# A change to a kernel

A Trainium2 kernel in Tile for eight cores. Each change is traced through the code before it is run; then its result is given, and at the end why.

## The inputs

From the reference program:

~~~python
kernel_name = 'mk_decoder_postln_d1_seqx_r4_27f9b8'
~~~

The reference program's inputs, by name, type and shape, before any split over the cores:

~~~text
x: bfloat16 [2, 1024, 256]
ctx_1024: bfloat16 [2, 77, 256]
L0_attn_Wq: bfloat16 [256, 1024]
L0_attn_Wk: bfloat16 [256, 1024]
L0_attn_Wv: bfloat16 [256, 1024]
L0_attn_Wo: bfloat16 [1024, 256]
L0_attn_bo: bfloat16 [256]
L0_xattn_w_q: bfloat16 [256, 1024]
L0_xattn_w_k: bfloat16 [256, 1024]
L0_xattn_w_v: bfloat16 [256, 1024]
L0_xattn_w_o: bfloat16 [1024, 256]
L0_ffn_w_r: bfloat16 [256, 1]
L0_ffn_b_r: bfloat16 [1]
L0_ffn_W1: bfloat16 [256, 1024]
L0_ffn_b1: bfloat16 [1024]
L0_ffn_W2: bfloat16 [1024, 256]
L0_ffn_b2: bfloat16 [256]
~~~

## The kernel

This version passes the check below. Parts that the changes do not touch are left out, as marked.

~~~python
import numpy as np
from concourse import mybir
import concourse.bass as bass
from concourse.masks import make_identity
AF = mybir.ActivationFunctionType
ALU = mybir.AluOpType
ET = mybir.EngineType
BF = mybir.dt.bfloat16
F32 = mybir.dt.float32
F16 = mybir.dt.float16
GROUPS = [list(range(8))]
AX = ("core_a", "core_b", "hbm")
EPS = 1e-5
def input_shard_spec():
    return {
        "L0_attn_Wq": (None, AX),
        "L0_attn_Wk": (None, AX),
        "L0_attn_Wv": (None, AX),
        "L0_xattn_w_k": (None, AX),
        "L0_xattn_w_v": (None, AX),
    }
def _rope_tables(dtype):
    d = np.arange(128) % 64
    freq = 1.0 / 10000.0 ** ((d // 2) * 2 / 64.0)
    ang = freq[:, None] * np.arange(1024)[None, :]
    cos = np.cos(ang)
    sin = np.sin(ang) * np.where(d % 2 == 0, -1.0, 1.0)[:, None]
    t = np.stack([cos.reshape(128, 4, 256), sin.reshape(128, 4, 256)], axis=2)
    return np.ascontiguousarray(t.astype(dtype))
class _Op:
    def __init__(self, engines, deps, fn, take=None, free=(), at=0.0, wait=None):
        self.engines = engines
        self.deps = [d for d in deps if d is not None]
        self.fn, self.take, self.free, self.at = fn, take, free, at
        self.users, self.rank, self.start, self.end, self.eng, self.slot = [], 0.0, None, None, None, None
        self.wait = wait
_LATENCY = {"P": 0.2, "A": 0.2, "D": 0.14, "G": 0.1, "X": 0.0}
class _Plan:
    def __init__(self, slots):
        self.ops, self.slots = [], dict(slots)
    def add(self, engines, deps, fn, **kw):
        op = _Op(engines, deps, fn, **kw)
        self.ops.append(op)
        return op
# ... lines 45 to 50 left out
        todo, free_at, now = list(self.ops), {}, 0.0
# ... lines 52 to 86 left out
        return sorted(self.ops, key=lambda o: o.start)
def kernel(tc, ins, outs):
    nc = tc.nc
    out = outs[0]
    x, ctx = ins["x"], ins["ctx_1024"]
# ... lines 92 to 102 left out
    ):
        def ld(shape, src, name, dt=BF, eng=None):
            t = cp.tile(shape, dt, name=name)
            (eng or nc.sync).dma_start(out=t[:], in_=src)
            return t
        def ld_row(n, src, name):
            t = cp.tile([128, n], BF, name=name)
            nc.gpsimd.memset(t[:], 0.0)
            nc.sync.dma_start(out=t[0:1, :], in_=src[:].unsqueeze(0))
            return t
        def mm(o, l, r, start=True, stop=True, **k):
            nc.tensor.matmul(o, lhsT=l, rhs=r, start=start, stop=stop, **k)
        def mtile(shape, dt=F32):
            return psM.tile(shape, dt, name="m", tag="m")
        def otile(shape, dt=F32):
            return psO.tile(shape, dt, name="o", tag="o")
        def stile(shape, dt=F32):
            return psS.tile(shape, dt, name="s", tag="s")
        def lt(shape, dt, name, b):
            return cp.tile(shape, dt, name=f"{name}_{b}")
        warm = cp.tile([128, 512], BF, name="warm")
        nc.vector.memset(warm[:], 0.0)
        ones = cp.tile([128, 128], BF, name="ones")
        nc.gpsimd.memset(ones[:], 1.0)
        idb = cp.tile([128, 128], BF, name="idb")
        nc.gpsimd.affine_select(out=idb[:], in_=ones[:], pattern=[[1, 128]], compare_op=ALU.is_equal,
                                fill=0.0, base=0, channel_multiplier=-1)
        mhalf = cp.tile([128, 1], F32, name="mhalf")
        nc.vector.memset(mhalf[:], -0.5)
        idf = cp.tile([128, 128], F32, name="idf")
        make_identity(nc, idf[:])
        vaug = []
        for b in range(2):
            t = cp.tile([128, 8, 2, 65], BF, name=f"vaug{b}")
            nc.gpsimd.memset(t[:, :, :, 64:65], 1.0)
            vaug.append(t)
        vme = cp.tile([77, 2, 2, 65], BF, name="vme")
        nc.gpsimd.memset(vme[:, :, :, 64:65], 1.0)
        xt = cp.tile([128, 8, 256], BF, name="xt")
        def ldx(h):
            nc.sync.dma_start(
                out=xt[:, 4 * h:4 * h + 4, :],
                in_=x[0, 512 * h:512 * h + 512, :].rearrange("(n p) c -> p n c", p=128))
        def cols(name):
            return ins[name].rearrange("(c p) n -> p c n", p=128)
        ldx(0)
        wk = ld([128, 2, 128], cols("L0_attn_Wk"), "wk", eng=nc.scalar)
        wq = ld([128, 2, 128], cols("L0_attn_Wq"), "wq", eng=nc.scalar)
        xo = cp.tile([128, 2, 256], BF, name="xo")
        nc.sync.dma_start(out=xo[:], in_=x[:, bass.ds(pid * 128, 128), :].rearrange("b p c -> p b c"))
        rope0 = ld([128, 2, 2, 256], rope_d[:, 0:2], "rope0", F16)
        ldx(1)
        wv = ld([128, 2, 128], cols("L0_attn_Wv"), "wv")
        rope1 = ld([128, 2, 2, 256], rope_d[:, 2:4], "rope1", F16)
        rope = [rope0, rope1]
        ctx_t = ld([77, 2, 256], ctx.rearrange("b s c -> s b c"), "ctx_t")
        wk2 = ld([128, 2, 128], cols("L0_xattn_w_k"), "wk2")
        wv2 = ld([128, 2, 128], cols("L0_xattn_w_v"), "wv2")
        wo = ld([128, 8, 256], cols("L0_attn_Wo"), "wo")
        bor = ld_row(256, ins["L0_attn_bo"], "bor")
        wq2 = ld([128, 2, 1024], cols("L0_xattn_w_q"), "wq2")
        wo2 = cp.tile([128, 8, 256], BF, name="wo2")
        wr_bc = ld([128, 256], ins["L0_ffn_w_r"].rearrange("d o -> (d o)").partition_broadcast(128), "wr_bc")
        br_bc = ld([128, 1], ins["L0_ffn_b_r"][:].partition_broadcast(128), "br_bc")
        b1r = ld_row(1024, ins["L0_ffn_b1"], "b1r")
        b2r = ld_row(256, ins["L0_ffn_b2"], "b2r")
        w1 = cp.tile([128, 2, 1024], BF, name="w1")
        w2 = cp.tile([128, 8, 256], BF, name="w2")
        xT = [cp.tile([128, 8, 2, 128], BF, name=f"xT{b}") for b in range(2)]
        QT = [cp.tile([128, 1024], F16, name=f"QT{b}") for b in range(2)]
        KT = [cp.tile([128, 1024], F16, name=f"KT{b}") for b in range(2)]
        OT = [cp.tile([128, 8, 128], BF, name=f"OT{b}") for b in range(2)]
        AT = [cp.tile([128, 8, 128], BF, name=f"AT{b}") for b in range(2)]
        chk = cp.tile([128, 66], F32, name="chk")
        rl = chk[:, 0:64].rearrange("p (b s) -> p b s", b=2)
        kT2 = cp.tile([128, 8, 2, 77], BF, name="kT2")
        kT2f = cp.tile([128, 8, 2, 77], F32, name="kT2f")
        v2aug = cp.tile([77, 8, 2, 2, 65], BF, name="v2aug")
        wall = [cp.tile([128, 8, 2], F32, name=f"wall{b}") for b in range(2)]
        og = [cp.tile([128, 8, 256], BF, name=f"og{b}") for b in range(2)]
        wks = cp.tile([128, 2, 128], BF, name="wks")
        wqs = cp.tile([128, 2, 128], BF, name="wqs")
        def swap_pairs(w, t):
            a = w[:].rearrange("p c (i two) -> p c i two", two=2)
            d = t[:].rearrange("p c (i two) -> p c i two", two=2)
            nc.vector.tensor_copy(d[:, :, :, 0], a[:, :, :, 1])
            nc.vector.tensor_copy(d[:, :, :, 1], a[:, :, :, 0])
        def dummy(n, src=None, cols=512):
            w = otile([128, 512])
            for _ in range(n):
                mm(w[:, 0:cols], warm[:, 0:128], warm[:, 0:cols] if src is None else src)
        plan = _Plan({"s": 2, "o": 2, "m": 2})
        now = {"plan": plan, "cc": None, "sems": [], "safe": False}
        cell = {}
        def add(*a, **k):
            return now["plan"].add(*a, **k)
        def psum(op, shape, dt=F32):
            return {"s": stile, "o": otile, "m": mtile}[op.slot](shape, dt)
        def at(t):
            return add({"X": 0.0}, [], lambda op: None, at=t)
        def copy(eng, o, i):
            (nc.scalar.copy if eng == "A" else nc.vector.tensor_copy)(o, i)
        def evac(cols):
            return {"A": 0.05 + 0.00084 * cols, "D": 0.06 + 0.00106 * cols}
        x_in = [at(3.25), at(5.6)]
        w_in = {"wk": at(3.2), "wq": at(3.7), "xo": at(4.0), "rope0": at(4.9), "wv": at(6.0), "rope1": at(6.8),
                "ctx": at(7.1), "wk2": at(7.5), "wv2": at(7.9), "wo": at(11.2), "wq2": at(12.8),
                "small": at(13.8)}
        def exchange(dst, src, **pat):
            sem = now["sems"].pop(0)
            inc = now["cc"].remote_dma_broadcast_einops(dst[:], src[:], remote_sem=sem, **pat)
            now["cc"].wait_inc(sem, inc, acquire=[dst[:]])
        def collective(dst, src, deps, us, **pat):
            trig = add({"G": 0.05}, deps, lambda op: exchange(dst, src, **pat))
            return add({"X": us}, [trig], lambda op: None)
        xT_op = {}
        for h in range(2):
            for q in range(2):
                def tr(op, h=h, q=q):
                    pt = cell["xT", h, q] = psum(op, [128, 2, 2, 128], BF)
                    for n in range(2):
                        for c in range(2):
                            nc.tensor.transpose(pt[:, n, c, :], xt[:, 4 * h + 2 * q + n, 128 * c:128 * c + 128], idb[:])
                def ev(op, h=h, q=q):
                    copy(op.eng, xT[0][:, 4 * h + 2 * q:4 * h + 2 * q + 2], cell["xT", h, q][:])
                a = add({"P": 0.27}, [x_in[h]], tr, take=["m"])
                xT_op[0, 2 * h + q] = add({"A": 0.48, "D": 0.34}, [a], ev, free=[a])
        xs = cp.tile([128, 2, 128], BF, name="xs")
        def tr(op):
            pt = cell["xs"] = psum(op, [128, 2, 128], BF)
            for c in range(2):
                nc.tensor.transpose(pt[:, c, :], xo[:, 1, 128 * c:128 * c + 128], idb[:])
        a = add({"P": 0.13}, [w_in["xo"]], tr, take=["o"])
        e = add({"A": 0.27, "D": 0.2}, [a], lambda op: copy(op.eng, xs[:], cell["xs"][:]), free=[a])
        e = collective(xT[1], xs, [e], 2.6, repeat="R p c t -> S p R c t")
        for q in range(4):
            xT_op[1, q] = e
        swap = {"k": add({"D": 0.27}, [w_in["wk"]], lambda op: swap_pairs(wk, wks)),
                "q": add({"D": 0.27}, [w_in["wq"]], lambda op: swap_pairs(wq, wqs))}
        proj_op, v_op, half_op = {}, {}, {}
        def project(q, which, early):
            w, ws, dst = (wk, wks, KT[0]) if which == "k" else (wq, wqs, QT[0])
            st = {}
            def mul(op):
                p = st["p"] = psum(op, [128, 2, 256])
                for k, ww in enumerate((w, ws)):
                    for c in range(2):
                        mm(p[:, k, :], ww[:, c, :], xT[0][:, 2 * q:2 * q + 2, c, :], c == 0, c == 1)
            def half(op):
                a = wp.tile([128, 2, 256], F16, name="qs")
                nc.scalar.copy(a[:], st["p"][:])
                st["p"] = a
            def rot(op):
                t = st["t"] = wp.tile([128, 2, 256], F16, name="t")
                nc.vector.tensor_tensor(out=t[:], in0=st["p"][:], in1=rope[q // 2][:, q % 2], op=ALU.mult)
            def tot(op):
                t = st["t"]
                nc.vector.tensor_tensor(out=dst[:, 256 * q:256 * q + 256], in0=t[:, 0, :], in1=t[:, 1, :], op=ALU.add)
# ... lines 261 to 265 left out
        def project_swap(q, which):
            w, dst = (wk, KT[1]) if which == "k" else (wq, QT[1])
            st = {}
            def mul(op):
                p = st["p"] = psum(op, [128, 256])
                for c in range(2):
                    mm(p[:], w[:, c, :], xT[1][:, 2 * q:2 * q + 2, c, :], c == 0, c == 1)
            def half(op):
                qq = st["qq"] = pp.tile([128, 2, 256], F16, name="qq")
                copy(op.eng, qq[:, 0, :], st["p"][:])
                v = qq[:].rearrange("(i two) k f -> i two k f", two=2)
                nc.sync.dma_start(out=v[:, 0, 1, :], in_=v[:, 1, 0, :])
                nc.sync.dma_start(out=v[:, 1, 1, :], in_=v[:, 0, 0, :])
            def rot(op):
                t = st["t"] = wp.tile([128, 2, 256], F16, name="t1")
                nc.vector.tensor_tensor(out=t[:], in0=st["qq"][:], in1=rope[q // 2][:, q % 2], op=ALU.mult)
            def tot(op):
                t = st["t"]
                (nc.vector if op.eng == "D" else nc.gpsimd).tensor_tensor(
                    out=dst[:, 256 * q:256 * q + 256], in0=t[:, 0, :], in1=t[:, 1, :], op=ALU.add)
            a = add({"P": 0.27}, [xT_op[1, q]], mul, take=["m"])
            e = half_op["last"] = add({"D": 0.33}, [a], half, free=[a])
            e = add({"X": 2.4}, [e], lambda op: None)
            e = add({"D": 0.335}, [e], rot)
            proj_op[1, q, which] = add({"G": 0.62}, [e], tot)
        def project_v(b, h):
            ns = slice(4 * h, 4 * h + 4)
            st = {}
            def mul(op):
                pv = st["p"] = psum(op, [128, 512])
                for n in range(4):
                    for c in range(2):
                        mm(pv[:, 128 * n:128 * n + 128], xT[b][:, 4 * h + n, c, :], wv[:, c, :], c == 0, c == 1)
            def ev(op):
                copy(op.eng, vaug[b][:, ns, :, 0:64], st["p"][:].rearrange("p (n h d) -> p n h d", n=4, h=2))
            a = add({"P": 0.53}, [xT_op[b, 2 * h], xT_op[b, 2 * h + 1], w_in["wv"]], mul, take=["m"])
            v_op[b, h] = add({"A": 0.478, "D": 0.602}, [a], ev, free=[a])
        for q, w, early in ((0, "k", 1), (0, "q", 1), (1, "q", 1), (1, "k", 1)):
            project(q, w, early)
# ... lines 305 to 310 left out
        for h in range(2):
            project_v(1, h)
        e = half_op["last"]
        for t, name in ((wo2, "L0_xattn_w_o"), (w1, "L0_ffn_W1"), (w2, "L0_ffn_W2")):
            e = add({"X": 2.5}, [e], lambda op, t=t, name=name: nc.sync.dma_start(out=t[:], in_=cols(name)))
            w_in[{"L0_xattn_w_o": "wo2", "L0_ffn_W1": "w1", "L0_ffn_W2": "w2"}[name]] = e
        groups = []
        for b in range(2):
            seq = [(b, i, k) for i in range(8) for k in range(i + 1)]
            groups += [seq[g:g + 4] for g in range(0, 36, 4)]
        s_ops, pv_last, at_op, state, out_t, checked = [], None, {}, {}, {0: [], 1: []}, []
        for g, blocks in enumerate(groups):
            def scores(op, g=g, blocks=blocks):
                s_ps = cell["s", g] = stile([128, 2, 4, 128])
                for j, (b, i, k) in enumerate(blocks):
                    for h in range(2):
                        r = slice(64 * h, 64 * h + 64)
                        mm(s_ps[:, h, j, :], KT[b][r, 128 * k:128 * k + 128], QT[b][r, 128 * i:128 * i + 128])
            def soft(op, g=g):
                p_sb = cell["p", g] = pp.tile([128, 2, 4, 128], BF, name="p")
                nc.scalar.activation(p_sb[:], cell["s", g][:], AF.Exp, scale=0.125)
            need = {proj_op[b, i // 2, "q"] for b, i, k in blocks} | {proj_op[b, k // 2, "k"] for b, i, k in blocks}
            a = add({"P": 0.48}, sorted(need, key=plan.ops.index), scores, take=["s"])
            s_ops.append(a)
            e = add({"A": 0.91}, [a], soft, free=[a])
            masks = {}
            for j, (b, i, k) in enumerate(blocks):
                if i == k:
                    def mask(op, g=g, j=j):
                        p_sb = cell["p", g]
                        nc.gpsimd.affine_select(
                            out=p_sb[:, :, j, :], in_=p_sb[:, :, j, :], pattern=[[0, 2], [1, 128]],
                            compare_op=ALU.is_ge, fill=0.0, base=0, channel_multiplier=-1)
                    masks[j] = add({"G": 0.351}, [e], mask)
            for first in range(4):
                b, i, k = blocks[first]
                if first and (i, b) == (blocks[first - 1][1], blocks[first - 1][0]):
                    continue
                js = [j for j in range(first, 4) if blocks[j][1] == i and blocks[j][0] == b]
                def values(op, g=g, js=js, blocks=blocks):
                    for j in js:
                        b, i, k = blocks[j]
                        q = i % 2
                        if k == 0 and q == 0:
                            state["o"] = otile([128, 2, 2, 65])
                        o_ps = cell["o", b, i // 2] = state["o"]
                        for h in range(2):
                            mm(o_ps[:, q, h, :], cell["p", g][:, h, j, :], vaug[b][:, k, h, :],
                               k == 0 and q == 0 and h == 0, k == i, skip_group_check=True)
# ... lines 360 to 366 left out
                if blocks[js[-1]][2] == i and i % 2 == 1:
                    st = {}
                    def inv(op, b=b, i=i):
                        r = rl[:, b, 2 * i - 2:2 * i + 2].rearrange("p (q h) -> p q h", q=2)
                        nc.vector.reciprocal(r, cell["o", b, i // 2][:, :, :, 64])
                    def norm(op, b=b, i=i, st=st):
                        r = rl[:, b, 2 * i - 2:2 * i + 2].rearrange("p (q h) -> p q h", q=2)
                        st["on"] = wp.tile([128, 2, 2, 64], BF, name="on")
                        nc.vector.tensor_tensor(out=st["on"][:], in0=cell["o", b, i // 2][:, :, :, 0:64],
                                                in1=r.unsqueeze(3).to_broadcast([128, 2, 2, 64]), op=ALU.mult)
                    def tr(op, st=st):
                        ot = st["ot"] = psum(op, [128, 2, 128], BF)
                        for qq in range(2):
                            nc.tensor.transpose(ot[:, qq, :], st["on"][:, qq].rearrange("p h d -> p (h d)"), idb[:])
                    def ev(op, b=b, i=i, st=st):
                        copy(op.eng, OT[b][:, i - 1:i + 1, :], st["ot"][:])
# ... lines 383 to 389 left out
        cT = cp.tile([128, 2, 2, 77], BF, name="cT")
        kme = cp.tile([128, 2, 77], BF, name="kme")
        def ctx_t1(op):
            pt = cell["cT"] = psum(op, [128, 2, 2, 128], BF)
            for c in range(2):
                for b in range(2):
                    nc.tensor.transpose(pt[:, c, b, 0:77], ctx_t[:, b, 128 * c:128 * c + 128], idb[0:77, 0:77])
        def ctx_k1(op):
            p = cell["kme"] = psum(op, [128, 2, 77])
            for c in range(2):
                mm(p[:], wk2[:, c, :], cT[:, c], c == 0, c == 1)
        def ctx_v1(op):
            p = cell["vme"] = psum(op, [128, 2, 128])
            for b in range(2):
                for c in range(2):
                    mm(p[0:77, b, :], cT[:, c, b, :], wv2[:, c, :], c == 0, c == 1)
        a = add({"P": 0.2}, [w_in["ctx"]], ctx_t1, take=["m"])
        ct = add({"D": 0.23}, [a], lambda op: copy(op.eng, cT[:], cell["cT"][:, :, :, 0:77]), free=[a])
        a = add({"P": 0.16}, [ct, w_in["wk2"]], ctx_k1, take=["m"])
        e = add({"D": 0.23}, [a], lambda op: copy(op.eng, kme[:], cell["kme"][:]), free=[a])
        k2_op = collective(kT2, kme, [e], 2.2, repeat="R p b s -> S p R b s")
        a = add({"P": 0.27}, [ct, w_in["wv2"]], ctx_v1, take=["m"])
        e = add({"D": 0.33}, [a], lambda op: copy(
            op.eng, vme[:, :, :, 0:64], cell["vme"][0:77].rearrange("p b (h d) -> p b h d", h=2)), free=[a])
        v2_op = collective(v2aug, vme, [e], 2.2, repeat="R p b h d -> S p R b h d")
        TAGS = ["m", "s"]
        flag = cp.tile([1, 1], mybir.dt.int32, name="flag")
        xexp = {0: [], 1: []}
        gelu_set = {}
        def layer_norm(b, src, dep, name):
            st, mv, ve, rs = (lt([128, n], F32, f"{name}{k}", b) for k, n in enumerate((6, 2, 1, 1)))
            e = add({"D": 0.335}, [dep], lambda op: nc.vector.bn_stats(st[:], src()[:]))
            m = add({"D": 0.075}, [e], lambda op: nc.vector.bn_aggr(mv[:], st[:]))
            e = add({"D": 0.07}, [m], lambda op: nc.vector.tensor_scalar(
                out=ve[:], in0=mv[:, 1:2], scalar1=EPS, scalar2=None, op0=ALU.add))
            e = add({"G": 0.505}, [e], lambda op: nc.gpsimd.tensor_tensor(
                out=rs[:], in0=ve[:], in1=mhalf[:], op=ALU.pow))
            return e, mv[:, 0:1], rs[:]
        def normalized(o, src, mean, rstd):
            nc.vector.tensor_scalar(out=o[:], in0=src[:], scalar1=mean, scalar2=rstd, op0=ALU.subtract, op1=ALU.mult)
        def norm_and_transpose(b, key, dep, name, slot_op):
            hi, full, T = lt([128, 256], BF, name + "b", b), lt([128, 256], F32, name, b), lt([128, 2, 128], BF, name + "T", b)
            nmr = lt([128, 1], F32, name + "n", b)
            rs_op, mean, rstd = layer_norm(b, lambda: cell[key], dep, name + "s")
            h_op = add({"D": 0.452}, [rs_op], lambda op: normalized(hi, cell[key], mean, rstd))
            def tr(op):
                pt = cell[key, "T"] = psum(op, [128, 2, 128], BF)
                for c in range(2):
                    nc.tensor.transpose(pt[:, c, :], hi[:, 128 * c:128 * c + 128], idb[:])
            a = add({"P": 0.13}, [h_op], tr, take=TAGS)
            t_op = add({"A": 0.27, "D": 0.2}, [a], lambda op: copy(op.eng, T[:], cell[key, "T"][:]), free=[a])
            n_op = add({"D": 0.07}, [rs_op], lambda op: nc.vector.tensor_scalar(
                out=nmr[:], in0=mean, scalar1=rstd, scalar2=-1.0, op0=ALU.mult, op1=ALU.mult))
            f_op = add({"A": 0.46}, [n_op, h_op], lambda op: nc.scalar.activation(
                full[:], cell[key][:], AF.Identity, bias=nmr[:], scale=rstd), free=[slot_op])
            return hi, full, T, h_op, f_op, t_op
        def cross(b, x1b, x1T, x1T_op, x1lo, lo_op, o2T):
            q2 = lt([128, 8, 128], BF, "q2", b)
            on = lt([128, 16, 64], BF, "on2", b)
            onf = on[:].rearrange("p h d -> p (h d)")
            o2_op = []
            for f in range(2):
                st = {}
                def query(op, f=f, st=st):
                    pq = st["q"] = psum(op, [128, 4, 128])
                    for m in range(4):
                        for c in range(2):
                            mm(pq[:, m, :], wq2[:, c, 128 * (4 * f + m):128 * (4 * f + m) + 128], x1T[:, c, :], c == 0, c == 1)
                def qev(op, f=f, st=st):
                    copy(op.eng, q2[:, 4 * f:4 * f + 4, :], st["q"][:])
                a = add({"P": 0.53}, [x1T_op, w_in["wq2"]], query, take=TAGS)
                q_op = add(evac(512), [a], qev, free=[a])
                hs = []
                for h in range(2):
                    def score(op, f=f, h=h, st=st):
                        s = st["s", h] = psum(op, [128, 4, 128])
                        r = slice(64 * h, 64 * h + 64)
                        for m in range(4):
                            mm(s[0:77, m, :], kT2[r, 4 * f + m, b, :], q2[r, 4 * f + m, :])
                    def soft(op, f=f, h=h, st=st):
                        p2 = st["p", h] = lt([128, 4, 128], BF, f"p2{f}{h}", b)
                        nc.scalar.activation(p2[0:77], st["s", h][0:77], AF.Exp, scale=0.125)
                    def value(op, f=f, h=h, st=st):
                        o = st["o", h] = psum(op, [128, 4, 65])
                        for m in range(4):
                            mm(o[:, m, :], st["p", h][0:77, m, :], v2aug[:, 4 * f + m, b, h, :])
                    def inv(op, f=f, h=h, st=st):
                        nc.vector.reciprocal(rl[:, b, 16 + 8 * f + 4 * h:20 + 8 * f + 4 * h], st["o", h][:, :, 64])
                    def norm(op, f=f, h=h, st=st):
                        r = rl[:, b, 16 + 8 * f + 4 * h:20 + 8 * f + 4 * h]
                        ov = on[:, 8 * f:8 * f + 8, :].rearrange("p (m h) d -> p m h d", h=2)
                        nc.vector.tensor_tensor(out=ov[:, :, h, :], in0=st["o", h][:, :, 0:64],
                                                in1=r.unsqueeze(2).to_broadcast([128, 4, 64]), op=ALU.mult)
                    a = add({"P": 0.38}, [q_op, k2_op], score, take=TAGS)
                    e = add({"A": 0.478}, [a], soft, free=[a])
                    xexp[b].append(e)
                    a = add({"P": 0.16}, [e, v2_op], value, take=TAGS)
                    e = add({"D": 0.09}, [a], inv)
                    checked.append(e)
                    hs.append(add({"D": 0.335}, [e], norm, free=[a]))
                def tr(op, f=f, st=st):
                    pt = st["t"] = psum(op, [128, 4, 128], BF)
                    for m in range(4):
                        nc.tensor.transpose(pt[:, m, :], onf[:, 128 * (4 * f + m):128 * (4 * f + m) + 128], idb[:])
                def tev(op, f=f, st=st):
                    copy(op.eng, o2T[:, 4 * f:4 * f + 4, :], st["t"][:])
                a = add({"P": 0.27}, hs, tr, take=TAGS)
                o2_op.append(add({"A": 0.478, "D": 0.34}, [a], tev, free=[a]))
            return o2_op
        def softmax_rows(out_p, s, n, name):
            top = sp.tile([128, n], F32, name=name + "top")
            nc.vector.reduce_max(top[:], s, mybir.AxisListType.X)
            nc.vector.tensor_tensor(out=s, in0=s, in1=top[:].unsqueeze(2).to_broadcast(list(s.shape)), op=ALU.subtract)
            nc.scalar.activation(out_p, s, AF.Exp, scale=0.125)
        def cross_safe(b, x1b, x1T, x1T_op, x1lo, lo_op, o2T):
            def run(op):
# ... lines 506 to 508 left out
                x1loT = sp.tile([128, 2, 128], BF, name="x1loT")
                nc.vector.tensor_copy(x1loT[:], pt[:])
                q2 = sp.tile([128, 8, 128], F32, name="q2f")
                on = sp.tile([128, 16, 64], BF, name="on2")
                onf = on[:].rearrange("p h d -> p (h d)")
                for f in range(2):
# ... lines 515 to 521 left out
                    for h in range(2):
# ... lines 523 to 526 left out
                        sc = sp.tile([128, 4, 77], F32, name="xsc")
                        nc.vector.tensor_copy(sc[:], ps[:])
                        p2 = sp.tile([128, 4, 77], BF, name="xp")
# ... lines 530 to 533 left out
                        p2T = sp.tile([77, 4, 128], BF, name="xpT")
# ... lines 535 to 538 left out
                        rr = sp.tile([128, 4], F32, name="xr")
# ... lines 540 to 548 left out
        def attention_safe(b):
            fine = sp.tile([128, 4, 2, 256], F32, name="rope_fine")
            nc.sync.dma_start(out=fine[:], in_=rope_fine_d[:, :])
            qk = {}
            for name, w, ws in (("q", wq, wqs), ("k", wk, wks)):
                dst = qk[name] = sp.tile([128, 1024], F32, name=name + "T_fine")
                for q in range(4):
# ... lines 556 to 559 left out
                    t = sp.tile([128, 2, 256], F32, name="t_fine")
                    nc.vector.tensor_tensor(out=t[:], in0=p[:], in1=fine[:, q], op=ALU.mult)
                    nc.vector.tensor_tensor(out=dst[:, 256 * q:256 * q + 256], in0=t[:, 0, :], in1=t[:, 1, :], op=ALU.add)
            for i in range(8):
                n = 128 * (i + 1)
                on = sp.tile([128, 2, 64], BF, name="on_safe")
                for h in range(2):
# ... lines 567 to 570 left out
                    sc = sp.tile([128, 1, 1024], F32, name="sc")
# ... lines 572 to 575 left out
                    p = sp.tile([128, 1024], BF, name="p_safe")
# ... lines 577 to 580 left out
                    pT = sp.tile([128, 8, 128], BF, name="pT_safe")
# ... lines 582 to 585 left out
                    rr = sp.tile([128, 1], F32, name="r_safe")
# ... lines 587 to 592 left out
        def recompute():
# ... lines 594 to 597 left out
            kmef = sp.tile([128, 2, 77], F32, name="kmef")
# ... lines 599 to 610 left out
        def post(b):
            def wo_first(op):
                p = cell["wo", b] = psum(op, [128, 256])
                mm(p[:], idb[:], xo[:, b, :], True, False)
                mm(p[:], ones[:], bor[:], False, False)
                for r in range(3):
                    mm(p[:], AT[b][:, r, :], wo[:, r, :], False, False)
            def wo_rest(op):
                for r in range(3, 8):
                    mm(cell["wo", b][:], AT[b][:, r, :], wo[:, r, :], False, r == 7)
            p_op = add({"P": 0.66}, [at_op[b], w_in["wo"]], wo_first, take=TAGS)
            e = add({"P": 0.66}, [p_op], wo_rest)
            x1b, x1, x1T, x1b_op, x1_op, x1T_op = norm_and_transpose(b, ("wo", b), e, "x1", p_op)
            x1lo = lt([128, 256], BF, "x1lo", b)
            lo_op = add({"G": 0.62}, [x1_op], lambda op: nc.gpsimd.tensor_tensor(
                out=x1lo[:], in0=x1[:], in1=x1b[:], op=ALU.subtract))
            o2T = lt([128, 8, 128], BF, "o2T", b)
            o2_op = (cross_safe if now["safe"] else cross)(b, x1b, x1T, x1T_op, x1lo, lo_op, o2T)
            def wo2_first(op):
                p = cell["wo2", b] = psum(op, [128, 256])
                mm(p[:], idb[:], x1b[:], True, False)
                mm(p[:], idb[:], x1lo[:], False, False)
                for r in range(4):
                    mm(p[:], o2T[:, r, :], wo2[:, r, :], False, False)
            def wo2_rest(op):
                for r in range(4, 8):
                    mm(cell["wo2", b][:], o2T[:, r, :], wo2[:, r, :], False, r == 7)
            p_op = add({"P": 0.79}, [o2_op[0], x1b_op, lo_op, w_in["wo2"]], wo2_first, take=TAGS)
            e = add({"P": 0.53}, [p_op, o2_op[1]], wo2_rest)
            x2b, x2, x2T, x2b_op, x2_op, x2T_op = norm_and_transpose(b, ("wo2", b), e, "x2", p_op)
            br_f, wf = lt([128, 1], F32, "br_f", b), lt([128, 2], F32, "wf", b)
            junk, wb = lt([128, 256], F32, "junk", b), lt([128, 128], F32, "wb", b)
            def prep(op):
                nc.vector.tensor_copy(br_f[:], br_bc[:])
                if b == 0 or now["safe"]:
                    nc.vector.memset(wf[:, 1:2], 0.0)
            e = add({"D": 0.1}, [x1T_op, w_in["small"]], prep)
            w_op = add({"D": 0.41}, [e, x2_op], lambda op: nc.vector.tensor_tensor_reduce(
                out=junk[:], in0=x2[:], in1=wr_bc[:], scale=1.0, scalar=br_f[:],
                op0=ALU.mult, op1=ALU.add, accum_out=wf[:, 0:1]))
            c_op = None
            if b == 1 and not now["safe"]:
                junk2, kept = cp.tile([128, 1024], BF, name="junk2"), cp.tile([128, 66], F32, name="kept")
                for bb in range(2):
                    checked.append(add({"A": 0.92}, [proj_op[bb, q, "k"] for q in range(4)],
                                       lambda op, bb=bb: nc.scalar.activation(
                                           junk2[:], KT[bb][:], AF.Identity, bias=1.0, scale=0.0,
                                           accum_out=chk[:, 64 + bb:65 + bb])))
                def check(op):
                    nc.vector.tensor_scalar(out=kept[:], in0=chk[:], scalar1=1e20, scalar2=1e-20, op0=ALU.min, op1=ALU.max)
                    nc.vector.tensor_tensor(out=kept[:], in0=kept[:], in1=chk[:], op=ALU.is_equal)
                    nc.vector.reduce_sum(wf[:, 1:2], kept[:], mybir.AxisListType.X)
                c_op = add({"D": 0.6}, [e, *checked], check)
            wall_op = collective(wall[b], wf, [w_op, c_op], 1.0, repeat="R p f -> S p R f")
            if c_op:
                bad8, flag_f = cp.tile([128, 8], BF, name="bad8"), cp.tile([1, 1], F32, name="flag_f")
                def bad_of(op):
                    nc.vector.tensor_scalar(out=bad8[:], in0=wall[1][:, :, 1], scalar1=66.5, scalar2=None, op0=ALU.is_lt)
                def bad_sum(op):
                    cell["bad"] = psum(op, [128, 8])
                    mm(cell["bad"][0:1, :], ones[:, 0:1], bad8[:])
                def bad_flag(op):
                    nc.vector.reduce_max(flag_f[:], cell["bad"][0:1, :], mybir.AxisListType.X)
                    nc.vector.tensor_scalar(out=flag[:], in0=flag_f[:], scalar1=0.5, scalar2=None, op0=ALU.is_gt)
# ... lines 675 to 677 left out
            e = add({"D": 0.135}, [w_op], lambda op: nc.vector.tensor_copy(wb[:], wf[:, 0:1].to_broadcast([128, 128])))
            def row(op):
                cell["row", b] = psum(op, [128, 128])
                nc.tensor.transpose(cell["row", b][:], wb[:], idf[:])
            r_op = add({"P": 0.15}, [e], row, take=TAGS)
            cmp, sel, tmp = lt([128, 8, 128], BF, "cmp", b), lt([128, 2], F32, "sel", b), lt([128, 256], F32, "tmp", b)
            e = add({"D": 1.14}, [r_op, wall_op], lambda op: nc.vector.tensor_tensor(
                out=cmp[:], in0=wall[b][:, :, 0:1].to_broadcast([128, 8, 128]),
                in1=cell["row", b][:].unsqueeze(1).to_broadcast([128, 8, 128]), op=ALU.is_ge), free=[r_op])
            def count(op):
                pc = cell["pc", b] = psum(op, [128, 1])
                for r in range(8):
                    mm(pc[:], cmp[:, r, :], ones[:, 0:1], r == 0, r == 7)
            a = add({"P": 0.22}, [e], count, take=TAGS)
            e = add({"D": 0.07}, [a], lambda op: nc.vector.tensor_scalar(
                out=sel[:, 0:1], in0=cell["pc", b][:], scalar1=511.5, scalar2=None, op0=ALU.is_le), free=[a])
            e = add({"D": 0.07}, [e], lambda op: nc.vector.tensor_scalar(
                out=sel[:, 1:2], in0=sel[:, 0:1], scalar1=-1.0, scalar2=2.0, op0=ALU.mult, op1=ALU.add))
            tmp_op = add({"D": 0.26}, [e], lambda op: nc.vector.tensor_scalar(
                out=tmp[:], in0=x2[:], scalar1=sel[:, 1:2], scalar2=None, op0=ALU.mult))
            hT = lt([128, 8, 128], BF, "hT", b)
            h_op = []
            for f in range(2):
                def up(op, f=f):
                    ph = cell["h", b, f] = psum(op, [128, 4, 128])
                    for m in range(4):
                        cs = slice(128 * (4 * f + m), 128 * (4 * f + m) + 128)
                        mm(ph[:, m, :], b1r[:, cs], ones[:], True, False)
                        for c in range(2):
                            mm(ph[:, m, :], w1[:, c, cs], x2T[:, c, :], False, c == 1)
                a = add({"P": 0.8}, [x2T_op, w_in["w1"]], up, take=TAGS)
                h_op.append(add({"A": 0.478}, [a, gelu_set["op"]], lambda op, f=f: nc.scalar.activation(
                    hT[:, 4 * f:4 * f + 4, :], cell["h", b, f][:], AF.Gelu), free=[a]))
            def down_first(op):
                p = cell["w2", b] = psum(op, [128, 256])
                mm(p[:], ones[:], b2r[:], True, False)
                for r in range(4):
                    mm(p[:], hT[:, r, :], w2[:, r, :], False, False)
            def down_rest(op):
                for r in range(4, 8):
                    mm(cell["w2", b][:], hT[:, r, :], w2[:, r, :], False, r == 7)
            p_op = add({"P": 0.66}, [h_op[0], w_in["w2"]], down_first, take=TAGS)
            e = add({"P": 0.53}, [p_op, h_op[1]], down_rest)
            r3, ob = lt([128, 256], F32, "r3", b), lt([128, 256], BF, "ob", b)
            e = add({"D": 0.4}, [e, tmp_op], lambda op: nc.vector.scalar_tensor_tensor(
                out=r3[:], in0=cell["w2", b][:], scalar=sel[:, 0:1], in1=tmp[:], op0=ALU.mult, op1=ALU.add), free=[p_op])
            e, mean, rstd = layer_norm(b, lambda: r3, e, "x3s")
            e = add({"D": 0.33}, [e], lambda op: normalized(ob, r3, mean, rstd))
            e = collective(og[b], ob, [e], 2.0, repeat="R p f -> S p R f")
            add({"X": 4.5}, [e], lambda op: nc.sync.dma_start(
                out=out[b].rearrange("(r p) c -> p r c", p=128), in_=og[b][:]))
        act_next = cp.tile([128, 1], F32, name="act_next")
        gelu_set["op"] = add({"A": 1.4}, [], lambda op: nc.scalar.activation(act_next[:], mhalf[:], AF.Gelu))
        for b in range(2):
            post(b)
        gelu_set["op"].deps = xexp[0] + xexp[1]
        order = plan.ops
        order.remove(gelu_set["op"])
        order.insert(max(order.index(e) for e in gelu_set["op"].deps) + 1, gelu_set["op"])
        def attention_done(op, tag):
            return tag != "s" or op in s_ops or all(a.start is not None for a in s_ops)
        order = plan.schedule(attention_done)
        begin = min(o.start for o in order if "P" in o.engines)
        quiet = max(o.end for o in order if o.slot == "o")
        pe = begin
        dummy(6)
        with tc.collective(
            replica_groups=GROUPS, sems=9,
            shared_outs=[t[:] for t in (xT[1], kT2, v2aug, *AT, *wall, *og)],
        ) as cc:
            now["cc"], now["sems"] = cc, list(cc.sems)
            with tc.manual_schedule(engines={ET.PE, ET.Activation, ET.DVE, ET.Pool, ET.SP}):
                for op in order:
                    if op.eng == "P":
                        idle = op.start - pe
                        pe = op.end
                        if op.start > quiet and idle > 0.3:
                            dummy(int(idle / 0.27))
                    op.fn(op)
# ... lines 757 to 762 left out
                now["cc"], now["sems"] = cc, list(cc.sems)
                recompute()
~~~

## The check

Each version is built for the chip and then run in the instruction-level simulator with its race detector on. The run must end, and the outputs must be finite and agree with the reference within bounds. A version can fail by a data race, a semaphore race, a deadlock, NaN or inf, wrong values, a read of memory that it has not written, or a refusal by the build. The simulator fills memory that was never written with NaN and refuses most reads of bytes that still belong to an earlier tile. Tile gives a tile its slot at its first write; tiles of one tag take their slots in the order in which the code first writes them, while other ready work may be reordered; a deadlock over slots is found when the kernel is built.

## Change 1, to the kernel above

~~~diff
--- before.py
+++ after.py
@@ -155,17 +155,17 @@
         wv = ld([128, 2, 128], cols("L0_attn_Wv"), "wv")
         rope1 = ld([128, 2, 2, 256], rope_d[:, 2:4], "rope1", F16)
         rope = [rope0, rope1]
-        ctx_t = ld([77, 2, 256], ctx.rearrange("b s c -> s b c"), "ctx_t")
-        wk2 = ld([128, 2, 128], cols("L0_xattn_w_k"), "wk2")
-        wv2 = ld([128, 2, 128], cols("L0_xattn_w_v"), "wv2")
-        wo = ld([128, 8, 256], cols("L0_attn_Wo"), "wo")
         bor = ld_row(256, ins["L0_attn_bo"], "bor")
-        wq2 = ld([128, 2, 1024], cols("L0_xattn_w_q"), "wq2")
-        wo2 = cp.tile([128, 8, 256], BF, name="wo2")
         wr_bc = ld([128, 256], ins["L0_ffn_w_r"].rearrange("d o -> (d o)").partition_broadcast(128), "wr_bc")
         br_bc = ld([128, 1], ins["L0_ffn_b_r"][:].partition_broadcast(128), "br_bc")
         b1r = ld_row(1024, ins["L0_ffn_b1"], "b1r")
         b2r = ld_row(256, ins["L0_ffn_b2"], "b2r")
+        wo = ld([128, 8, 256], cols("L0_attn_Wo"), "wo")
+        ctx_t = ld([77, 2, 256], ctx.rearrange("b s c -> s b c"), "ctx_t")
+        wk2 = ld([128, 2, 128], cols("L0_xattn_w_k"), "wk2")
+        wv2 = ld([128, 2, 128], cols("L0_xattn_w_v"), "wv2")
+        wq2 = cp.tile([128, 2, 1024], BF, name="wq2")
+        wo2 = cp.tile([128, 8, 256], BF, name="wo2")
         w1 = cp.tile([128, 2, 1024], BF, name="w1")
         w2 = cp.tile([128, 8, 256], BF, name="w2")
         xT = [cp.tile([128, 8, 2, 128], BF, name=f"xT{b}") for b in range(2)]
@@ -204,17 +204,16 @@
             (nc.scalar.copy if eng == "A" else nc.vector.tensor_copy)(o, i)
         def evac(cols):
             return {"A": 0.05 + 0.00084 * cols, "D": 0.06 + 0.00106 * cols}
-        x_in = [at(3.25), at(5.6)]
-        w_in = {"wk": at(3.2), "wq": at(3.7), "xo": at(4.0), "rope0": at(4.9), "wv": at(6.0), "rope1": at(6.8),
-                "ctx": at(7.1), "wk2": at(7.5), "wv2": at(7.9), "wo": at(11.2), "wq2": at(12.8),
-                "small": at(13.8)}
+        x_in = [at(3.25), at(5.95)]
+        w_in = {"wk": at(3.2), "wq": at(3.7), "xo": at(4.1), "rope0": at(5.2), "wv": at(6.3), "rope1": at(7.1),
+                "small": at(9.0), "wo": at(10.9), "ctx": at(11.2), "wk2": at(11.5), "wv2": at(11.9)}
         def exchange(dst, src, **pat):
             sem = now["sems"].pop(0)
             inc = now["cc"].remote_dma_broadcast_einops(dst[:], src[:], remote_sem=sem, **pat)
             now["cc"].wait_inc(sem, inc, acquire=[dst[:]])
-        def collective(dst, src, deps, us, **pat):
+        def collective(dst, src, deps, us, not_before=0.0, **pat):
             trig = add({"G": 0.05}, deps, lambda op: exchange(dst, src, **pat))
-            return add({"X": us}, [trig], lambda op: None)
+            return add({"X": us}, [trig], lambda op: None, at=not_before)
         xT_op = {}
         for h in range(2):
             for q in range(2):
@@ -225,7 +224,7 @@
                             nc.tensor.transpose(pt[:, n, c, :], xt[:, 4 * h + 2 * q + n, 128 * c:128 * c + 128], idb[:])
                 def ev(op, h=h, q=q):
                     copy(op.eng, xT[0][:, 4 * h + 2 * q:4 * h + 2 * q + 2], cell["xT", h, q][:])
-                a = add({"P": 0.27}, [x_in[h]], tr, take=["m"])
+                a = add({"P": 0.43 if h == 0 else 0.27}, [x_in[h]], tr, take=["m"])
                 xT_op[0, 2 * h + q] = add({"A": 0.48, "D": 0.34}, [a], ev, free=[a])
         xs = cp.tile([128, 2, 128], BF, name="xs")
         def tr(op):
@@ -234,7 +233,7 @@
                 nc.tensor.transpose(pt[:, c, :], xo[:, 1, 128 * c:128 * c + 128], idb[:])
         a = add({"P": 0.13}, [w_in["xo"]], tr, take=["o"])
         e = add({"A": 0.27, "D": 0.2}, [a], lambda op: copy(op.eng, xs[:], cell["xs"][:]), free=[a])
-        e = collective(xT[1], xs, [e], 2.6, repeat="R p c t -> S p R c t")
+        e = collective(xT[1], xs, [e], 1.85, not_before=5.8, repeat="R p c t -> S p R c t")
         for q in range(4):
             xT_op[1, q] = e
         swap = {"k": add({"D": 0.27}, [w_in["wk"]], lambda op: swap_pairs(wk, wks)),
@@ -285,7 +284,7 @@
                     out=dst[:, 256 * q:256 * q + 256], in0=t[:, 0, :], in1=t[:, 1, :], op=ALU.add)
             a = add({"P": 0.27}, [xT_op[1, q]], mul, take=["m"])
             e = half_op["last"] = add({"D": 0.33}, [a], half, free=[a])
-            e = add({"X": 2.4}, [e], lambda op: None)
+            e = add({"X": 3.0}, [e], lambda op: None)
             e = add({"D": 0.335}, [e], rot)
             proj_op[1, q, which] = add({"G": 0.62}, [e], tot)
         def project_v(b, h):
@@ -311,9 +310,9 @@
         for h in range(2):
             project_v(1, h)
         e = half_op["last"]
-        for t, name in ((wo2, "L0_xattn_w_o"), (w1, "L0_ffn_W1"), (w2, "L0_ffn_W2")):
-            e = add({"X": 2.5}, [e], lambda op, t=t, name=name: nc.sync.dma_start(out=t[:], in_=cols(name)))
-            w_in[{"L0_xattn_w_o": "wo2", "L0_ffn_W1": "w1", "L0_ffn_W2": "w2"}[name]] = e
+        for t, key, name in ((wq2, "wq2", "L0_xattn_w_q"), (wo2, "wo2", "L0_xattn_w_o"),
+                             (w1, "w1", "L0_ffn_W1"), (w2, "w2", "L0_ffn_W2")):
+            e = w_in[key] = add({"X": 2.0}, [e], lambda op, t=t, name=name: nc.sync.dma_start(out=t[:], in_=cols(name)))
         groups = []
         for b in range(2):
             seq = [(b, i, k) for i in range(8) for k in range(i + 1)]
@@ -330,9 +329,9 @@
                 p_sb = cell["p", g] = pp.tile([128, 2, 4, 128], BF, name="p")
                 nc.scalar.activation(p_sb[:], cell["s", g][:], AF.Exp, scale=0.125)
             need = {proj_op[b, i // 2, "q"] for b, i, k in blocks} | {proj_op[b, k // 2, "k"] for b, i, k in blocks}
-            a = add({"P": 0.48}, sorted(need, key=plan.ops.index), scores, take=["s"])
+            a = add({"P": 0.37}, sorted(need, key=plan.ops.index), scores, take=["s"])
             s_ops.append(a)
-            e = add({"A": 0.91}, [a], soft, free=[a])
+            e = last_exp = add({"A": 0.91}, [a], soft, free=[a])
             masks = {}
             for j, (b, i, k) in enumerate(blocks):
                 if i == k:
@@ -417,21 +416,30 @@
         xexp = {0: [], 1: []}
         gelu_set = {}
         def layer_norm(b, src, dep, name):
-            st, mv, ve, rs = (lt([128, n], F32, f"{name}{k}", b) for k, n in enumerate((6, 2, 1, 1)))
+            st, mv, rs = (lt([128, n], F32, f"{name}{k}", b) for k, n in enumerate((6, 2, 1)))
             e = add({"D": 0.335}, [dep], lambda op: nc.vector.bn_stats(st[:], src()[:]))
             m = add({"D": 0.075}, [e], lambda op: nc.vector.bn_aggr(mv[:], st[:]))
-            e = add({"D": 0.07}, [m], lambda op: nc.vector.tensor_scalar(
-                out=ve[:], in0=mv[:, 1:2], scalar1=EPS, scalar2=None, op0=ALU.add))
-            e = add({"G": 0.505}, [e], lambda op: nc.gpsimd.tensor_tensor(
-                out=rs[:], in0=ve[:], in1=mhalf[:], op=ALU.pow))
-            return e, mv[:, 0:1], rs[:]
+            e = add({"G": 0.505}, [m], lambda op: nc.gpsimd.tensor_scalar(
+                out=rs[:], in0=mv[:, 1:2], scalar1=EPS, scalar2=-0.5, op0=ALU.add, op1=ALU.pow))
+            return m, e, mv[:, 0:1], rs[:]
         def normalized(o, src, mean, rstd):
             nc.vector.tensor_scalar(out=o[:], in0=src[:], scalar1=mean, scalar2=rstd, op0=ALU.subtract, op1=ALU.mult)
-        def norm_and_transpose(b, key, dep, name, slot_op):
+        def norm_and_transpose(b, key, dep, name, slot_op, dot=None):
             hi, full, T = lt([128, 256], BF, name + "b", b), lt([128, 256], F32, name, b), lt([128, 2, 128], BF, name + "T", b)
             nmr = lt([128, 1], F32, name + "n", b)
-            rs_op, mean, rstd = layer_norm(b, lambda: cell[key], dep, name + "s")
-            h_op = add({"D": 0.452}, [rs_op], lambda op: normalized(hi, cell[key], mean, rstd))
+            mid = lt([128, 256], BF, name + "c", b)
+            m_op, rs_op, mean, rstd = layer_norm(b, lambda: cell[key], dep, name + "s")
+            c_op = add({"D": 0.4}, [m_op], lambda op: nc.vector.tensor_scalar(
+                out=mid[:], in0=cell[key][:], scalar1=mean, scalar2=None, op0=ALU.subtract))
+            d_op = w_op = None
+            if dot:
+                d_op = add({"D": 0.41}, [m_op], lambda op: nc.vector.scalar_tensor_tensor(
+                    out=dot["junk"][:], in0=cell[key][:], scalar=mean, in1=wr_bc[:],
+                    op0=ALU.subtract, op1=ALU.mult, accum_out=dot["raw"][:]))
+                w_op = add({"D": 0.07}, [d_op, rs_op, dot["dep"]], lambda op: nc.vector.tensor_scalar(
+                    out=dot["to"], in0=dot["raw"][:], scalar1=rstd, scalar2=dot["bias"][:], op0=ALU.mult, op1=ALU.add))
+            h_op = add({"D": 0.14}, [rs_op, c_op], lambda op: nc.vector.tensor_scalar(
+                out=hi[:], in0=mid[:], scalar1=rstd, scalar2=None, op0=ALU.mult))
             def tr(op):
                 pt = cell[key, "T"] = psum(op, [128, 2, 128], BF)
                 for c in range(2):
@@ -440,9 +448,9 @@
             t_op = add({"A": 0.27, "D": 0.2}, [a], lambda op: copy(op.eng, T[:], cell[key, "T"][:]), free=[a])
             n_op = add({"D": 0.07}, [rs_op], lambda op: nc.vector.tensor_scalar(
                 out=nmr[:], in0=mean, scalar1=rstd, scalar2=-1.0, op0=ALU.mult, op1=ALU.mult))
-            f_op = add({"A": 0.46}, [n_op, h_op], lambda op: nc.scalar.activation(
+            f_op = add({"A": 0.46}, [n_op, c_op, d_op], lambda op: nc.scalar.activation(
                 full[:], cell[key][:], AF.Identity, bias=nmr[:], scale=rstd), free=[slot_op])
-            return hi, full, T, h_op, f_op, t_op
+            return hi, full, T, h_op, f_op, t_op, w_op
         def cross(b, x1b, x1T, x1T_op, x1lo, lo_op, o2T):
             q2 = lt([128, 8, 128], BF, "q2", b)
             on = lt([128, 16, 64], BF, "on2", b)
@@ -620,9 +628,9 @@
                     mm(cell["wo", b][:], AT[b][:, r, :], wo[:, r, :], False, r == 7)
             p_op = add({"P": 0.66}, [at_op[b], w_in["wo"]], wo_first, take=TAGS)
             e = add({"P": 0.66}, [p_op], wo_rest)
-            x1b, x1, x1T, x1b_op, x1_op, x1T_op = norm_and_transpose(b, ("wo", b), e, "x1", p_op)
+            x1b, x1, x1T, x1b_op, x1_op, x1T_op, _ = norm_and_transpose(b, ("wo", b), e, "x1", p_op)
             x1lo = lt([128, 256], BF, "x1lo", b)
-            lo_op = add({"G": 0.62}, [x1_op], lambda op: nc.gpsimd.tensor_tensor(
+            lo_op = add({"G": 0.62}, [x1_op, x1b_op], lambda op: nc.gpsimd.tensor_tensor(
                 out=x1lo[:], in0=x1[:], in1=x1b[:], op=ALU.subtract))
             o2T = lt([128, 8, 128], BF, "o2T", b)
             o2_op = (cross_safe if now["safe"] else cross)(b, x1b, x1T, x1T_op, x1lo, lo_op, o2T)
@@ -636,23 +644,23 @@
                 for r in range(4, 8):
                     mm(cell["wo2", b][:], o2T[:, r, :], wo2[:, r, :], False, r == 7)
             p_op = add({"P": 0.79}, [o2_op[0], x1b_op, lo_op, w_in["wo2"]], wo2_first, take=TAGS)
-            e = add({"P": 0.53}, [p_op, o2_op[1]], wo2_rest)
-            x2b, x2, x2T, x2b_op, x2_op, x2T_op = norm_and_transpose(b, ("wo2", b), e, "x2", p_op)
+            w2_op = add({"P": 0.53}, [p_op, o2_op[1]], wo2_rest)
             br_f, wf = lt([128, 1], F32, "br_f", b), lt([128, 2], F32, "wf", b)
+            raw = lt([128, 1], F32, "raw", b)
             junk, wb = lt([128, 256], F32, "junk", b), lt([128, 128], F32, "wb", b)
             def prep(op):
                 nc.vector.tensor_copy(br_f[:], br_bc[:])
                 if b == 0 or now["safe"]:
                     nc.vector.memset(wf[:, 1:2], 0.0)
             e = add({"D": 0.1}, [x1T_op, w_in["small"]], prep)
-            w_op = add({"D": 0.41}, [e, x2_op], lambda op: nc.vector.tensor_tensor_reduce(
-                out=junk[:], in0=x2[:], in1=wr_bc[:], scale=1.0, scalar=br_f[:],
-                op0=ALU.mult, op1=ALU.add, accum_out=wf[:, 0:1]))
+            x2b, x2, x2T, x2b_op, x2_op, x2T_op, w_op = norm_and_transpose(
+                b, ("wo2", b), w2_op, "x2", p_op,
+                {"junk": junk, "raw": raw, "dep": e, "bias": br_f, "to": wf[:, 0:1]})
             c_op = None
             if b == 1 and not now["safe"]:
                 junk2, kept = cp.tile([128, 1024], BF, name="junk2"), cp.tile([128, 66], F32, name="kept")
                 for bb in range(2):
-                    checked.append(add({"A": 0.92}, [proj_op[bb, q, "k"] for q in range(4)],
+                    checked.append(add({"A": 0.92}, [last_exp],
                                        lambda op, bb=bb: nc.scalar.activation(
                                            junk2[:], KT[bb][:], AF.Identity, bias=1.0, scale=0.0,
                                            accum_out=chk[:, 64 + bb:65 + bb])))
@@ -693,7 +701,7 @@
                 out=sel[:, 0:1], in0=cell["pc", b][:], scalar1=511.5, scalar2=None, op0=ALU.is_le), free=[a])
             e = add({"D": 0.07}, [e], lambda op: nc.vector.tensor_scalar(
                 out=sel[:, 1:2], in0=sel[:, 0:1], scalar1=-1.0, scalar2=2.0, op0=ALU.mult, op1=ALU.add))
-            tmp_op = add({"D": 0.26}, [e], lambda op: nc.vector.tensor_scalar(
+            tmp_op = add({"D": 0.26}, [e, x2_op], lambda op: nc.vector.tensor_scalar(
                 out=tmp[:], in0=x2[:], scalar1=sel[:, 1:2], scalar2=None, op0=ALU.mult))
             hT = lt([128, 8, 128], BF, "hT", b)
             h_op = []
@@ -721,11 +729,14 @@
             r3, ob = lt([128, 256], F32, "r3", b), lt([128, 256], BF, "ob", b)
             e = add({"D": 0.4}, [e, tmp_op], lambda op: nc.vector.scalar_tensor_tensor(
                 out=r3[:], in0=cell["w2", b][:], scalar=sel[:, 0:1], in1=tmp[:], op0=ALU.mult, op1=ALU.add), free=[p_op])
-            e, mean, rstd = layer_norm(b, lambda: r3, e, "x3s")
+            _, e, mean, rstd = layer_norm(b, lambda: r3, e, "x3s")
             e = add({"D": 0.33}, [e], lambda op: normalized(ob, r3, mean, rstd))
-            e = collective(og[b], ob, [e], 2.0, repeat="R p f -> S p R f")
-            add({"X": 4.5}, [e], lambda op: nc.sync.dma_start(
-                out=out[b].rearrange("(r p) c -> p r c", p=128), in_=og[b][:]))
+            parts = 2 if b == 1 and not now["safe"] else 1
+            for n in range(parts):
+                r = slice(128 // parts * n, 128 // parts * (n + 1))
+                c = collective(og[b][r], ob[r], [e], 2.0, repeat="R p f -> S p R f")
+                add({"X": 4.5}, [c], lambda op, r=r: nc.sync.dma_start(
+                    out=out[b].rearrange("(r p) c -> p r c", p=128)[r], in_=og[b][r]))
         act_next = cp.tile([128, 1], F32, name="act_next")
         gelu_set["op"] = add({"A": 1.4}, [], lambda op: nc.scalar.activation(act_next[:], mhalf[:], AF.Gelu))
         for b in range(2):
@@ -742,7 +753,7 @@
         pe = begin
         dummy(6)
         with tc.collective(
-            replica_groups=GROUPS, sems=9,
+            replica_groups=GROUPS, sems=10,
             shared_outs=[t[:] for t in (xT[1], kT2, v2aug, *AT, *wall, *og)],
         ) as cc:
             now["cc"], now["sems"] = cc, list(cc.sems)
~~~

### Trace

1. Hunks in order.
 - Preamble: the loads of `bor`, `wr_bc`, `br_bc`, `b1r`, `b2r`, `wo` move ahead of `ctx_t`, `wk2`, `wv2`; `wq2` becomes a bare `cp.tile`.
 - `at(...)` estimates change; the `w_in` key "wq2" leaves the dict.
 - `collective` gains `not_before`; transpose and wait costs change.
 - The late-load loop gains `wq2` as first entry and sets `w_in[key]`.
 - Score cost changes; `last_exp` is named.
 - `layer_norm` drops `ve`, does add and pow in one Pool instruction, and returns four values.
 - `norm_and_transpose` gains `mid`, `d_op`, `w_op` and returns seven values.
 - `lo_op` gains `x1b_op`; the router dot moves; the `checked` ops depend on `last_exp`; `tmp_op` gains `x2_op`.
 - The last output exchange is split over 64-partition halves; `sems=9` becomes 10.

2. Does any printed reader of `wq2` come before its new write? The load is `nc.sync.dma_start(out=t[:], in_=cols(name))`, with t=wq2 on the first trip (key "wq2"), then wo2, w1 and w2 on the last. `t` and `name` are bound as lambda defaults. `query` in `cross` has deps `[x1T_op, w_in["wq2"]]`, and that key is set before `post` is called. The emission order is `sorted(..., key=lambda o: o.start)`, so the DMA is emitted before the matmul, and Tile supplies the semaphore. "ctx", "wk2", "wv2", "wo" and "small" remain in the dict.

3. Could the changed estimates alter correctness? `at=not_before` is an existing parameter of `_Op`. The times steer the order; data waits are generated from the accesses. The lines of `schedule` are partly left out, so the order itself cannot be worked out here. The `dummy` count depends on idle time, but its tile is written and never read by a consumer.

4. `layer_norm`: `nc.gpsimd.tensor_scalar(out=rs[:], in0=mv[:, 1:2], scalar1=EPS, scalar2=-0.5, op0=ALU.add, op1=ALU.pow)`. Both operands are SBUF fp32 `[128, 1]`, so the PSUM ban on GpSimd is not touched. The value is (var+1e-5)^-0.5, as before. Pow on this engine was already used in tensor form; the Trainium skill does not say whether the scalar form takes it, so some doubt remains. `mv` is written by `bn_aggr`, op `m`, the dep. The enumerate yields sizes 6, 2, 1 for `st, mv, rs`: three names, three values. `mhalf` still serves `act_next`. Both printed callers unpack four: `m_op, rs_op, mean, rstd` and `_, e, mean, rstd`.

5. `norm_and_transpose`, the PSUM reads. `cell[key]` is read by `bn_stats`, `c_op`, `d_op` and `f_op`. Can the slot be given away while one is still due? `f_op` has `free=[slot_op]` and deps `[n_op, c_op, d_op]`; `n_op` follows `rs_op`, `m_op` and `bn_stats`. All four readers are therefore emitted by `f_op`. `h_op` now reads only `mid` and `rstd`, with deps `[rs_op, c_op]`. For key "wo", `d_op` is None, and `_Op` filters None.

6. `d_op`: in0 is PSUM fp32, in1 is `wr_bc` in SBUF, the scalar is `mean` in SBUF. The PSUM page of the Trainium skill allows one tensor input from PSUM per VectorE instruction, and pointer scalars do not count: legal. `junk` and `raw` are fp32, so no low-precision accumulator arises. The sum is Σ(x−mean)·w; `w_op` then gives raw·rstd + br, the algebra of the old dot on `x2` plus `br_f`. Its two pointer scalars, `rstd` and `br_f`, are both F32, as the VectorE page demands. Writers: `raw` by `d_op`, `rstd` by `rs_op`, `br_f` by `prep` through `dot["dep"]`; all three are deps. `br_f`, `raw`, `junk` and `wf` are created above the call. The reduction of the `accum_out` form being add is assumed by the kernel, and no printed line states it.

7. Same-engine hazard: `d_op` writes `raw` and `w_op` reads it as an input shortly after on VectorE. The VectorE page warns that the drain does not order this. Tile tracks the access and places the wait; the ops are not inside `tile_critical` but a manual schedule, whose printed use already has `reciprocal` followed by `norm` reading `rl`.

8. Values: `hi` is rounded to bf16 in `mid`, then again after the multiply. For x1 the residual `x1lo = x1 - x1b` is taken against the stored `x1b`, so `idb·x1b + idb·x1lo` still restores x1. The query path and the FFN input of x2 carry one extra bf16 rounding, about 2^-9 relative. The router score stays fp32, so a changed selection needs a near tie.

9. Displaced dependencies. Before, `f_op` followed `h_op`, so `lo_op` needed only `x1_op`; now `lo_op` names `x1b_op` also. Before, `tmp_op` reached `x2_op` through `w_op`; now `x2_op` is listed. `c_op` uses `e`, still `prep`, since the call results go into other names. `wall_op` depends on `w_op` and `c_op`; for b=0 column 1 is zeroed by `prep`, an ancestor of `w_op`.

10. `checked` with `[last_exp]`: are all of `KT[0]` and `KT[1]` written by then? Group 17 has blocks (1,7,4)…(1,7,7), needing directly only K parts 2 and 3 of batch 1. Parts 0 and 1, and all of batch 0, are needed by earlier groups, not by a printed dep of `last_exp`. So a plan that ran group 17 before group 9 could emit the Identity before a KT write, an unwritten read. The "s" tag has 2 slots, each freed by the group's exp, and earlier groups feed the accumulation in `state["o"]`, started at `k == 0`. The chain through `pv_last` and the ranking in `schedule` are left out. Groups are added in sequence and part 0 feeds the first group of its batch, so early parts should be long done. It does not close on one line, but no failure follows.

11. Split output: b=1 gives parts=2, r=0:64 then 64:128. `og[b][r]` is `[64, 8, 256]`, `ob[r]` is `[64, 256]`, matching "R p f -> S p R f". A partition count other than 128 already occurs with `vme` at 77. Inside `exchange`, `dst[:]` and `src[:]` reslice the view whole. Each out DMA depends on its own `c` and reads its own half, with `r=r` bound. The second half's remote writes fall on partitions 64–127, disjoint from the first DMA's reads. Both halves of `ob` are written by one op before either trigger.

12. Semaphores popped: xT[1], kT2, v2aug, two AT, two wall, one og[0], two og[1] = 10, equal to `sems=10`. The AT lines are left out, but 9 fitted the old count of 1+1+1+2+2+2. In safe mode parts is 1, so that call's demand is unchanged.

13. Space: `mid` adds four tiles of 512 bytes and `raw` two tiny ones; the pool lines are left out and growth is about 2 KiB, with `ve` removed.

14. Weighing: no certain fault was met. The riskiest new access is the Identity over `KT[bb]` behind `[last_exp]`, resting on the group order; next are the scalar pow on Pool and the partial `acquire`. The PSUM reuse closes on `[n_op, c_op, d_op]`, the moved `x2` read on `[e, x2_op]`. The forecast is a pass, with an unwritten KT read or a build refusal as the remaining risks.

Verdict before the run: it passes the check (chance of passing: 77 in 100).

### Result

The version was refused by the build.

~~~text
AssertionError: tensor_scalar on nc.gpsimd: op0=add and op1=pow must each be one of bypass, add, subtract, mult, max, min, is_equal, is_gt, is_ge, is_le, is_lt, the Pool engine's TENSOR_SCALAR op set (neuron-cc: NCC_IXCG966 "Instruction engine check failed (Pool)"; a bit-vector op pair is a Vector-engine-only form there, NCC_IBIR766). not_equal and the bit-vector ops run on nc.vector.tensor_scalar; divide, pow, mod and abs_max on neither engine's tensor_scalar
~~~

## Trying a fix

The message refuses a `tensor_scalar` on `nc.gpsimd` with `op0=add` and `op1=pow`: Pool's set for that instruction has `add` but not `pow`, and Vector's `tensor_scalar` has no `pow` either. The only printed line with this pair is in `layer_norm`, where the change fused the addition of `EPS` and the power -0.5; step 4 doubted it but let it pass. Every norm goes through this helper, so one place is at fault. A repair has to compute the power by another form. The passing kernel used `nc.gpsimd.tensor_tensor` with `mhalf` for it, after a Vector `tensor_scalar` add into `ve`. Moving the fused call to Vector would be refused too. The early return of `m`, on which `c_op` and `d_op` rest, can stay.

~~~diff
--- before.py
+++ after.py
@@ -417,9 +417,11 @@
         gelu_set = {}
         def layer_norm(b, src, dep, name):
-            st, mv, rs = (lt([128, n], F32, f"{name}{k}", b) for k, n in enumerate((6, 2, 1)))
+            st, mv, ve, rs = (lt([128, n], F32, f"{name}{k}", b) for k, n in enumerate((6, 2, 1, 1)))
             e = add({"D": 0.335}, [dep], lambda op: nc.vector.bn_stats(st[:], src()[:]))
             m = add({"D": 0.075}, [e], lambda op: nc.vector.bn_aggr(mv[:], st[:]))
-            e = add({"G": 0.505}, [m], lambda op: nc.gpsimd.tensor_scalar(
-                out=rs[:], in0=mv[:, 1:2], scalar1=EPS, scalar2=-0.5, op0=ALU.add, op1=ALU.pow))
+            e = add({"D": 0.07}, [m], lambda op: nc.vector.tensor_scalar(
+                out=ve[:], in0=mv[:, 1:2], scalar1=EPS, scalar2=None, op0=ALU.add))
+            e = add({"G": 0.505}, [e], lambda op: nc.gpsimd.tensor_tensor(
+                out=rs[:], in0=ve[:], in1=mhalf[:], op=ALU.pow))
             return m, e, mv[:, 0:1], rs[:]
         def normalized(o, src, mean, rstd):
~~~

Both instructions are the ones that the passing kernel built, and `mhalf` is written in the preamble, so this refusal should be gone. `ve` adds one fp32 column per norm, a few bytes. The build stopped early, so later parts are untested: `scalar_tensor_tensor` with `accum_out`, the 64-partition exchanges of `og[1]`, and the `KT` reads behind `last_exp`. The added Vector op can shift the planned order. These weigh moderately; a pass is more likely than not. Chance of passing: 75 in 100.

The patched version passed the check.

The run confirms that the fused scalar form was what the build refused, and the rest of change 1 passes with it gone; the patched version was not run on a chip. The patch cures the fault for the check. It gives up only the fusion: `ve` and a separate Vector add are back between `bn_aggr` and the power. The early return of `m` and the split output exchange stay.

## Why change 1 failed

The deciding rule comes from the message: which ALU ops are legal depends on the instruction form and the engine together, and both ops of a two-op `tensor_scalar` have to be legal there. Before the change, `layer_norm` kept to it by giving `nc.vector.tensor_scalar` only the addition into `ve`, and leaving the power to `nc.gpsimd.tensor_tensor`, with its exponent read from the tile `mhalf`.

On a chip. The build refuses this version, so no program exists and nothing reaches a chip.

The trace in hindsight. Step 4 stood on the faulty line. It checked operand memory, dtype and arithmetic, saw that pow had been used on Pool only "in tensor form", and left the point as "some doubt". Step 14 named it again but ranked it behind the `KT[bb]` read.

What was assumed is that an op allowed in `tensor_tensor` on Pool is likely allowed in `tensor_scalar` too. The printed code gave a warning: the old lines split the add and the power over two engines and kept a constant tile `mhalf` as the tensor exponent (the `act_next` activation reads it too), though `tensor_scalar` with two ops is used elsewhere, as in `op0=ALU.subtract, op1=ALU.mult`. That is a hint, not proof; the list itself appears only in the message.

Step 10's concern about an unwritten `KT` applies to the patched version also, which passed, so the check did not report it. The counts of step 12 (ten sends, `sems=10`, two of the sends being the `AT` ones in left-out lines) and step 4 (three names, three sizes) hold on recount; the patched `layer_norm` has four names and four sizes.

To carry over. When a change moves an ALU op to another instruction form or engine, check each op against what that form takes on that engine; `pow` accepted in Pool's `tensor_tensor` says nothing about `tensor_scalar`, which refuses it on both `nc.gpsimd` and `nc.vector`.
